# A change to a kernel

A Trainium2 kernel in raw Bass. Each change is traced through the code before it is run; then its result is given, and at the end why.

## The inputs

The reference program's inputs, by name, type and shape:

~~~text
x: float32 [6250, 128]
src: int32 [106250]
dst: int32 [106250]
edge_weight: float32 [106250]
L0_gnn_W1l: float32 [128, 128]
L0_gnn_b1l: float32 [128]
L0_gnn_W1r: float32 [128, 128]
L0_gnn_W2l: float32 [128, 128]
L0_gnn_b2l: float32 [128]
L0_gnn_W2r: float32 [128, 128]
L1_gnn_W_conv: float32 [128, 64]
L1_gnn_b_conv: float32 [64]
L1_gnn_W_lin: float32 [64, 128]
L1_gnn_b_lin: float32 [128]
L2_gnn_W1: float32 [128, 128]
L2_gnn_b1: float32 [128]
L2_gnn_W2: float32 [128, 128]
L2_gnn_b2: float32 [128]
L3_gnn_batch_ptr: int32 [11]
L3_gnn_W: float32 [3, 4, 128, 128]
L3_gnn_bias: float32 [3, 128]
L3_gnn_gamma: float32 [3, 128]
L3_gnn_beta: float32 [3, 128]
~~~

## The kernel

This version passes the check below. Parts that the changes do not touch are left out, as marked.

~~~python
import concourse.bass as bass
from concourse import mybir
from contextlib import ExitStack
F32 = mybir.dt.float32
I32 = mybir.dt.int32
ALU = mybir.AluOpType
ACT = mybir.ActivationFunctionType
P = 128
N, D, E = 6250, 128, 106250
D1 = 64
TILES = -(-N // P)
LAST = N - (TILES - 1) * P
CHUNKS = 832
STEPS = CHUNKS + TILES - 1
# ... lines 15 to 17 left out
NQ = 16
RING = 64
SUB = 8
BATCH = 4
BODY = 16
GT = 7
GROUPS = TILES // GT
PAD_DST = 1 << 20
EPS = 1e-5
HOPS = 3
LAYERS = 3
LINKS = 24
STAGES = 5
assert RING >= NQ + TILES - 1 and STEPS % (BODY) == 0 and CHUNKS % RING == 0 and TILES % GT == 0
C0 = 432
T0 = 25
TEND = 31
WALK = C0 + TEND + 1
WIDE = (TILES - T0) * P
EDGE0 = C0 * P
LANE = (CHUNKS - C0) * P // P
QS = 8
# ... lines 40 to 48 stand in the diff
    ctx = ExitStack()
    with ctx:
        def sb(name, shape, dt=F32):
            return ctx.enter_context(nc.sbuf_tensor(name, shape, dt))
        def pb(name, shape):
# ... lines 54 to 60 stand in the diff
        counts = nc.dram_tensor("counts", (TILES * P, WIDE), F32, kind="Internal").ap()
        weights = nc.dram_tensor("weights", (TILES * P, WIDE), F32, kind="Internal").ap()
        x_kept = nc.dram_tensor("x_kept", (TILES, P, D), F32, kind="Internal").ap().rearrange("t p d -> p t d")
        xres = sb("xres", [P, TILES, D])
        hcur = sb("hcur", [P, TILES, D])
        outacc = xres
        acc = sb("acc", [P, TILES, D])
        degs = sb("degs", [P, TILES, 2])
        rcnt = sb("rcnt", [P, TILES])
        dinv = sb("dinv", [P, 2, TILES])
# ... lines 71 to 76 left out
        flag = sb("flag", [1, 4])
# ... lines 78 to 80 left out
        matrix = sb("matrix", [P, 2, WIDE])
        hrow = sb("hrow", [P, 2, D])
# ... lines 83 to 86 left out
        ring = sb("ring", [P, RING, D])
# ... lines 88 to 90 left out
        zin = zz[:, 0:2 * GT, :]
        zT = zz[:, 2 * GT:4 * GT, :]
        zflat = zz[:, :, :].rearrange("p t d -> p (t d)")[:, 0:WIDE]
        tb = sb("tb", [P, GT, D])
# ... lines 95 to 99 left out
        w0 = sb("w0", [P, 4, D])
        wc = sb("wc", [P, D1])
        wlin = sb("wlin", [D1, D])
        bc = sb("bc", [D1, 1])
        w2 = sb("w2", [P, 2, D])
        w3 = sb("w3", [P, LAYERS * (HOPS + 1), D])
        rows = sb("rows", [P, len(ROWS), D])
        rows3 = sb("rows3", [P, 3, LAYERS, D])
        ident = sb("ident", [P, P])
# ... lines 109 to 124 left out
        tile_f = oflat[0:1, 3584:3584 + STEPS]
# ... lines 126 to 139 left out
        pwide = pb("pwide", [P, WIDE])
        pT = pwide[:, 0:2048]
        pO = pwide[:, 2048:3072]
# ... lines 143 to 147 left out
        landed = [sem(f"landed{q}") for q in range(NQ)]
# ... lines 149 to 155 left out
        lanes_in, p_flag, v_flag, lanes_ready, lane_staged, swept, sweep_ready, merge_ps, x_copied, kept = names(
            "lanes_in p_flag v_flag lanes_ready lane_staged swept sweep_ready merge_ps x_copied kept")
        zeroed_counts, zeroed_weights = ([sem(f"zeroed_{m}{i}") for i in range(2)] for m in ("counts", "weights"))
        acc_final = sem("acc_final")
        v_same = sem("v_same")
        acc_merged = sem("acc_merged")
        scattered = [sem(f"scattered{q}") for q in range(QS)]
        arrived = [sem(f"arrived{q}") for q in range(2)]
        pool_go, pe_go, act_go, dve_go, sp_go = names("pool_go pe_go act_go dve_go sp_go")
# ... lines 165 to 171 stand in the diff
                self.hybrid = hybrid
                self.steps = WALK if hybrid else STEPS
                self.chunks = C0 if hybrid else CHUNKS
            def step(self, a):
                return a * self.steps + (STEP0 + DEG)
            def added(self, a):
                return a * (self.steps + 1) + (ACC0 + DEG + 1)
            def built(self, a):
# ... lines 180 to 189 left out
        def zero(eng, matrix_, zeroed, go):
            def one(s, par):
                eng.dma_start(matrix_[bass.ds(s * P, P), :], zflat).then_inc(zeroed[par], 16)
# ... lines 193 to 199 left out
            eng.wait_ge(zeroed[0], TILES // 2 * 16)
            one(TILES - 1, 0)
        def wait_zeroed(eng, zeroed):
            for par in range(2):
                eng.wait_ge(zeroed[par], (TILES + 1 - par) // 2 * 16)
        def stages(eng, way, stage_of):
            for a in range(STAGES):
                stage_of(way, a, a, None)
# ... lines 208 to 213 stand in the diff
            return kind in (0, 1, "hop1")
        block = ctx.enter_context(nc.Block())
        @block.sync
        def _(sp):
            d, s, w = A["dst"], A["src"], A["edge_weight"]
            sp.wait_ge(v_nat, 3)
            for nat, a in ((dnat_i, d), (snat_i, s), (wnat, w)):
                k6 = 6 * P
# ... lines 222 to 225 left out
            sp.dma_start(xres[:, 0:TILES - 1, :],
                         A["x"][0:(TILES - 1) * P, :].rearrange("(t p) d -> p t d", p=P)).then_inc(in_x, 16)
            sp.dma_start(xres[0:LAST, TILES - 1, :], A["x"][(TILES - 1) * P:N, :]).then_inc(in_x, 16)
            sp.wait_ge(v_nat, 6)
            sp.dma_start(dst_pad.rearrange("(k p) e -> p k e", p=P), dnat).then_inc(pad_out, 16)
            sp.dma_start(wgt_pad.rearrange("(k p) e -> p k e", p=P), wnat).then_inc(pad_out, 16)
            sp.dma_start(src_pad.rearrange("(k p) e -> p k e", p=P), snat).then_inc(pad_out, 16)
            sp.dma_start(first_dst[:, :], d[EDGE0:EDGE0 + 1].rearrange("(p e) -> p e", p=1)).then_inc(lanes_in, 16)
            sp.wait_ge(pad_out, 48)
            for to, pad, by in ((l_dst, dst_pad, 0), (l_dst2, dst_pad, LAP), (l_src, src_pad, 0), (l_wgt, wgt_pad, 0)):
# ... lines 236 to 242 stand in the diff
                def dense(way, a, kind, layer):
                    if way.hybrid:
                        m = weights if layer is not None else counts
                        mv_ = m.rearrange("(s p) n -> p s n", p=P)
                        if kind == 0:
                            for q in range(QS):
                                sp.wait_ge(scattered[q], LAP * 32)
                            sp.wait_ge(x_copied, 16)
                        else:
                            sp.wait_ge(table_done, a * (GROUPS * 16))
# ... lines 253 to 275 stand in the diff
                        sp.dma_start(x_kept, hcur[:, :, :]).then_inc(kept, 16)
                stages(sp, way, dense)
                total = STAGES + LAYERS * HOPS
                sp.wait_ge(tb_ready, total * GROUPS)
                sp.dma_start(xres[:, :, :], x_kept).then_inc(kept, 16)
                for g in range(GROUPS):
                    sp.wait_ge(tb_ready, total * GROUPS + g + 1)
                    lo, hi = g * GT, (g + 1) * GT
                    n = GT if hi < TILES else GT - 1
                    sp.dma_start(out_v[:, lo:lo + n, :], tb[:, 0:n, :]).then_inc(out_done, 16)
                    if n < GT:
                        sp.dma_start(out[(TILES - 1) * P:N, :], tb[0:LAST, GT - 1, :]).then_inc(out_done, 16)
# ... lines 288 to 291 left out
        def _(pool):
# ... lines 293 to 296 left out
            pool.memset(ident[:, :], 0.0).then_inc(g_const, 1)
# ... lines 298 to 307 left out
            def scatter(which, m, rounds, first):
                for par in range(2):
                    before = which * LAP + rounds * 2 + par
                    pool.wait_ge(lane_staged, before + 1)
                    for q in range(QS):
                        if not first or par:
                            pool.wait_ge(scattered[q], before * 16)
                            pool.wait_ge(scattered[(q + 1) % QS], before * 16)
                        pool.sem_inc(pool_go, 1)
                        pool.indirect_dma_start(
                            out=m.rearrange("s (n a) -> (s n) a", a=1),
                            out_offset=bass.IndirectOffsetOnAxis(ap=lane_i[:, par, q:q + 1], axis=0),
# ... lines 320 to 330 left out
            def gather(way, a, kind, layer):
                if kind == 0:
                    pool.wait_ge(v_tabs, 1)
                    pool.wait_ge(x_copied, 16)
                else:
                    pool.wait_ge(table_done, a * (GROUPS * 16))
                    pool.sem_inc(pool_go, 1)
                def lap(it, n, lag=False):
                    for s in range(0, n, SUB):
                        pool.wait_ge(pe_step, way.step(a) + it * RING + (s + SUB - NQ))
                        if s % NQ == 0:
                            pool.wait_ge(idx_staged, a * (way.chunks // NQ) + it * (RING // NQ) + (s // NQ + 1))
                        pool.sem_inc(pool_go, 1)
                        for c in range(s, s + SUB):
# ... lines 345 to 351 stand in the diff
                with pool.Fori(0, laps) as it:
                    lap(it, RING)
                if rest:
                    lap(laps, rest, way.hybrid)
            ways(pool, "pool", whole)
        @block.scalar
        def _(act):
            for i, n in enumerate(SQUARE):
                act.dma_start(wraw[:, i, :], A[n]).then_inc(in_w, 16)
            act.dma_start(wc[:, :], A["L1_gnn_W_conv"]).then_inc(in_w, 16)
            act.dma_start(wlin[:, :], A["L1_gnn_W_lin"]).then_inc(in_w, 16)
            act.dma_start(bc[:, :], A["L1_gnn_b_conv"].rearrange("(n a) -> n a", a=1)).then_inc(in_w, 16)
            act.dma_start(w2[:, 0, :], A["L2_gnn_W1"]).then_inc(in_w, 16)
            act.dma_start(w2[:, 1, :], A["L2_gnn_W2"]).then_inc(in_w, 16)
            act.dma_start(w3[:, :, :], A["L3_gnn_W"].rearrange("l k i o -> i (l k) o")).then_inc(in_w, 16)
# ... lines 367 to 372 left out
            def whole(way):
                if way.hybrid:
# ... lines 375 to 378 left out
                    def stage_round(which, r, par, first):
                        if not first:
                            for q in range(QS):
                                act.wait_ge(scattered[q], (which * LAP + par - 1) * 16 + r * 32)
                            act.sem_inc(act_go, 1)
# ... lines 384 to 386 left out
                        act.activation(lane_v[:, par:par + 1, :], (wgt_v if which else ones_v)[:, this, :],
                                       ACT.Copy).then_inc(lane_staged, 1)
# ... lines 389 to 397 left out
                with act.Fori(0, GROUPS) as g:
                    root(act, g + (3 + LAYERS) * GROUPS)
            def dense(way, a, kind, layer):
                if kind == 0:
                    act.wait_ge(v_tabs, 1)
                    wait_zeroed(act, zeroed_weights)
                def quarter(it, q):
                    act.wait_ge(pe_step, way.step(a) + it * RING + ((q + 1) * NQ - RING))
# ... lines 406 to 423 stand in the diff
                    for j in range(GT):
                        ins = act.activation(zin[:, j, :], acc[:, bass.ds(g * GT + j, 1), :], ACT.Copy,
                                             scale=scale[:, bass.ds(g * GT + j, 1)])
                    if uses_h(kind):
                        ins = act.activation(zin[:, GT:2 * GT, :], (xres if kind == 0 else hcur)[:, bass.ds(g * GT, GT), :],
                                             ACT.Copy)
                    ins.then_inc(z_ready, 1)
                def transposed(g):
                    act.wait_ge(zt_ps, a * GROUPS + g + 1)
                    act.sem_inc(act_go, 1)
                    for lo in range(0, n, 4):
                        hi = min(lo + 4, n)
                        last = act.activation(zT[:, lo:hi, :].rearrange("p t n -> p (t n)"),
                                              pT[:, lo * P:hi * P], ACT.Copy)
                    last.then_inc(zt_ready, 1)
                def hidden(g):
                    if kind == 2:
                        act.wait_ge(h64_ps, g + 1)
                        act.sem_inc(act_go, 1)
                        for lo, hi in ((0, 4), (4, 7)):
                            last = act.activation(zT[0:D1, GT + lo:GT + hi, :].rearrange("p t n -> p (t n)"),
                                                  pT[0:D1, lo * P:hi * P], ACT.Relu, bias=bc[:, :])
                        last.then_inc(h64_ready, 1)
                def norm(g):
                    first = {1: 0, 2: 1, 4: 2}.get(kind)
                    if first is not None:
# ... lines 450 to 462 stand in the diff
                    hidden(g + 1)
                transposed(GROUPS - 1)
                norm(GROUPS - 2)
                hidden(GROUPS - 1)
                norm(GROUPS - 1)
            def root(act, n):
                act.wait_ge(var_ready, n + 1)
                act.sem_inc(act_go, 1)
# ... lines 471 to 473 left out
        def _(pe):
# ... lines 475 to 480 left out
            for s in range(CG):
                n = min(P, STEPS - s * P)
                for k in range(CG):
                    last = pe.matmul(pT[0:n, 1024 + s:1025 + s], ge[:, k, s * P:s * P + n], ones[:, 0:1],
                                     start=(k == 0), stop=(k == CG - 1))
            last.then_inc(p_tabs, 1)
            pe.wait_ge(v_nat, 6)
            for k in range(CG):
                last = pe.transpose(pO[:, k * P:(k + 1) * P], snat[:, k, :], ident[:, :])
            last.then_inc(p_tabs, 1)
            pe.wait_ge(in_w, 16 * (10 + len(ROWS) + 3))
            for i in range(4):
                last = pe.transpose(pstep[0][:, i * P:(i + 1) * P], wraw[:, i, :], ident[:, :])
            last.then_inc(p_tabs, 1)
# ... lines 495 to 497 left out
            for k in range(CG):
                last = pe.transpose(pT[:, k * P:(k + 1) * P], dstep[:, k, :], ident[:, :])
            last.then_inc(p_tabs, 1)
            for k in range(CG):
                last = pe.transpose(pT[:, 1024 + k * P:1024 + (k + 1) * P], wstep[:, k, :], ident[:, :])
            last.then_inc(p_tabs, 1)
# ... lines 504 to 506 left out
            with pe.Fori(0, STEPS // BODY) as it:
                for j in range(BODY):
                    if j % BATCH == 0:
                        pe.wait_ge(hot_ready, it * (BODY // BATCH) + (j // BATCH + 1))
                        pe.sem_inc(pe_go, 1)
                        pe.wait_ge(acc_done, it * BODY + (ACC0 + j - (BATCH - 1)))
                        pe.sem_inc(pe_go, 1)
# ... lines 514 to 517 left out
            def step(way, a, it, j, gathers, lag):
                if j % BATCH == 0:
                    pe.wait_ge(hot_ready, way.built(a) + it * (BODY // BATCH) + (j // BATCH + 1))
                    pe.wait_ge(acc_done, way.added(a) + it * BODY + (j - (BATCH - 1)))
                if gathers:
                    pe.wait_ge(landed[j], (a * (way.chunks // NQ) + it + (0 if lag else 1)) * 16)
                pe.sem_inc(pe_go, 1)
                slot = pe.snap(slots[j], min_val=0, max_val=RING - 1)
                pe.matmul(pstep[j // BATCH % 2][:, j % BATCH * D:(j % BATCH + 1) * D], hot[:, j, :],
                          ring[:, bass.ds(slot, 1), :], start=True, stop=True).then_inc(pe_step, 1)
            def load_slots(it):
# ... lines 529 to 554 stand in the diff
                    pe.wait_ge(post_done, a * GROUPS + 1)
                    pe.wait_ge(arrived[0], (a * (SWEEP + 1) + 1) * 32)
                    pe.sem_inc(pe_go, 1)
                    for b in range(6):
# ... lines 559 to 612 stand in the diff
            V = nc.vector
            count = [0]
            def link(ins):
                count[0] += 1
                ins.then_inc(v_chain, 1)
                dve.wait_ge(v_chain, count[0])
            V.memset(xres[:, TILES - 1, :], 0.0)
# ... lines 620 to 622 left out
            V.memset(zflat, 0.0).then_inc(v_nat, 1)
            V.memset(chunk_idx[:, :], 0)
            dve.sem_inc(post_done, 1)
# ... lines 626 to 640 left out
            for k in range(CG):
                last = V.tensor_scalar(ge[:, k, :], step_f, cf[:, k:k + 1], None, ALU.is_ge)
            last.then_inc(p_walk, 1)
            dve.wait_ge(p_tabs, 1)
            half = STEPS // 2
# ... lines 646 to 671 left out
            link(V.tensor_scalar(l_src, l_src, float(PAD_SRC), float(WIDE), ALU.add, ALU.mult))
            link(V.tensor_copy(l_ci, l_dst))
            link(V.tensor_copy(l_si, l_src))
            link(V.tensor_tensor(l_idx, l_ci, l_si, ALU.add))
            dve.sem_inc(lanes_ready, 1)
            dve.wait_ge(p_flag, 1)
            link(V.tensor_copy(flag[:, 0:1], first_dst[:, :]))
            link(V.tensor_scalar(flag[:, 1:2], flag[:, 0:1], float(T0 * P), None, ALU.is_ge))
            link(V.tensor_scalar(flag[:, 2:3], flag[:, 0:1], float((TEND + 1) * P), None, ALU.is_lt))
# ... lines 681 to 688 stand in the diff
            link(V.tensor_tensor(base_col[:, :], number[:, :], chunk_col[:, :], ALU.subtract))
            link(V.tensor_scalar(base_col[:, :], base_col[:, :], float(P), None, ALU.mult))
            dve.wait_ge(walk_dma, 16 * 2 * CG)
            for k in range(CG):
                last = V.tensor_scalar(dstep[:, k, :], dstep[:, k, :], base_col[:, k:k + 1], None, ALU.subtract)
            last.then_inc(v_walk, 1)
            dve.wait_ge(p_tabs, 2)
            V.tensor_copy(src_idx[:, :], pO[:, 0:CG * P])
# ... lines 697 to 710 left out
            def walk_start(weighted):
                for j in range(2 * BATCH):
                    ins = build(0, j, weighted)
                    if j % BATCH == BATCH - 1:
                        ins.then_inc(hot_ready, 1)
            def walk(stepped, added, lo, hi, weighted, to_all, width):
                with dve.Fori(lo, hi) as it:
                    for q in range(0, BODY, 4):
                        dve.load(tiles[q % 8:q % 8 + 4], tile_row[0:1, bass.ds(it * BODY + q, 4)])
                        for j in range(q, q + BATCH):
                            ins = build(it, j + 2 * BATCH, weighted)
                            if j % BATCH == BATCH - 1:
                                ins.then_inc(hot_ready, 1)
                            tile = dve.snap(tiles[j % 8], min_val=0, max_val=TILES - 1)
                            if j == q:
                                dve.wait_ge(pe_step, stepped + it * BODY + (j + BATCH))
                            dve.wait_ge(acc_done, added + it * BODY + (j + 1))
                            dve.sem_inc(dve_go, 1)
                            to = to_all[:, bass.ds(tile, 1), :]
                            c = j % BATCH * width
                            V.tensor_tensor(to, to, pstep[j // BATCH % 2][:, c:c + width].rearrange("p (a d) -> p a d", a=1),
                                            ALU.add).then_inc(acc_done, 1)
                dve.wait_ge(acc_done, added + (hi * BODY + 1))
                dve.sem_inc(dve_go, 1)
# ... lines 735 to 754 left out
            degrees()
            def whole(way):
                if way.hybrid:
                    link(V.tensor_tensor(dst_rel[:, C0:WALK], dst_rel[:, C0:WALK], tail_mask[:, :], ALU.add))
                stages(dve, way, dense)
                final()
            def dense(way, a, kind, layer):
# ... lines 762 to 767 stand in the diff
                if kind in (1, 2, 4, "hop2"):
                    row = rows3[:, 0, bass.ds(layer, 1), :] if kind == "hop2" else rows[:, kind:kind + 1, :]
                    V.tensor_tensor(xres[:, :, :], xres[:, :, :], row.broadcast_to([P, TILES, D]), ALU.add)
                bodies = way.steps // BODY
                walk(way.step(a), way.added(a), 0, MERGE if way.hybrid else bodies, weighted, acc, D)
                if way.hybrid:
                    dve.wait_ge(merge_ps, a + 1)
                    dve.sem_inc(dve_go, 1)
                    V.tensor_tensor(acc[:, T0:TILES, :], acc[:, T0:TILES, :],
# ... lines 777 to 783 stand in the diff
                after = None if kind == 0 else dinv[:, 0, :] if kind in (1, 2, 3) else dinv[:, 1, :]
                def tile(g, j):
                    return bass.ds(g * GT + j, 1)
                def tiles_of(g):
                    return bass.ds(g * GT, GT)
                def passed_on(g):
                    if kind in ("hop1", "hop2"):
                        dve.wait_ge(tb_free, a * GROUPS + g + 1)
                        dve.sem_inc(dve_go, 1)
                        for j in range(GT):
                            ins = V.tensor_scalar(tb[:, j, :], acc[:, tile(g, j), :], scale[:, tile(g, j)],
                                                  after[:, tile(g, j)], ALU.mult, ALU.mult)
                        ins.then_inc(tb_ready, 1)
                def finished(g):
                    G = a * GROUPS + g
                    links = [0]
                    def chained(ins):
                        links[0] += 1
                        ins.then_inc(v_group, 1)
                        dve.wait_ge(v_group, G * LINKS + links[0])
                        dve.sem_inc(dve_go, 1)
                    sl = tiles_of(g)
                    dve.wait_ge(o_ps, G + 1)
                    dve.sem_inc(dve_go, 1)
                    po = pO[:, 0:GT * P].rearrange("p (t d) -> p t d", t=GT)
                    if kind == "hop1":
                        V.tensor_tensor(outacc[:, sl, :], po, hcur[:, sl, :], ALU.add).then_inc(post_done, 1)
                    elif kind == "hop2":
                        V.tensor_tensor(outacc[:, sl, :], outacc[:, sl, :], po, ALU.add).then_inc(post_done, 1)
                    elif kind in (0, 3):
                        chained(V.tensor_tensor(t[:, :, :], po, rows[:, kind:kind + 1, :].broadcast_to([P, GT, D]), ALU.add))
                        dve.sem_inc(post_done, 1)
                        if kind == 0:
                            V.tensor_scalar(hcur[:, sl, :], t[:, :, :], 0.0, None, ALU.max).then_inc(tb_ready, 1)
                        else:
                            for j in range(GT):
                                ins = V.tensor_scalar(acc[:, tile(g, j), :], t[:, j, :], 0.0, after[:, tile(g, j)],
                                                      ALU.max, ALU.mult)
                            ins.then_inc(tb_ready, 1)
                    else:
                        chained(V.tensor_tensor(t[:, :, :], po, (outacc if kind == "hop3" else xres)[:, sl, :], ALU.add))
                        dve.sem_inc(post_done, 1)
                        first = {1: 0, 2: 1, 4: 2}.get(kind)
                        n = first * GROUPS + g if first is not None else (layer + 3) * GROUPS + g
                        if kind == "hop3":
                            moments(n, chained)
                            gamma, beta = (rows3[:, i, bass.ds(layer, 1), :] for i in (1, 2))
                            for j in range(GT):
                                ins = V.scalar_tensor_tensor(t[:, j, :], t[:, j, :], mv[:, j, 0:1], gamma, ALU.subtract, ALU.mult)
                            chained(ins)
                            for j in range(GT):
                                ins = V.scalar_tensor_tensor(t[:, j, :], t[:, j, :], rstd[:, j:j + 1], beta, ALU.mult, ALU.add)
                            chained(ins)
                            V.tensor_scalar(hcur[:, sl, :], t[:, :, :], 0.0, None, ALU.max)
# ... lines 838 to 844 stand in the diff
                        else:
# ... lines 846 to 857 stand in the diff
                    dve.wait_ge(post_done, G + 2)
# ... lines 859 to 867 stand in the diff
            def moments(n, chained):
                for j in range(GT):
                    ins = V.bn_stats(stats[:, j, :], t[:, j, :])
                chained(ins)
                for j in range(GT):
                    ins = V.bn_aggr(mv[:, j, :], stats[:, j, :])
                chained(ins)
# ... lines 875 to 877 left out
                dve.sem_inc(dve_go, 1)
                chained(V.reciprocal(rstd[:, :], sd[:, :]))
            def normalise(n, chained, to):
                moments(n, chained)
                for j in range(GT):
                    ins = V.tensor_scalar(to(j), t[:, j, :], mv[:, j, 0:1], rstd[:, j:j + 1], ALU.subtract, ALU.mult)
                chained(ins)
            def final():
# ... lines 886 to 888 left out
                with dve.Fori(0, GROUPS) as g:
                    G = g + total * GROUPS
                    def chained(ins):
                        start[0] += 1
                        ins.then_inc(v_group, 1)
                        dve.wait_ge(v_group, G * LINKS + start[0])
                        dve.sem_inc(dve_go, 1)
# ... lines 896 to 898 left out
                    dve.sem_inc(dve_go, 1)
# ... lines 900 to 921 left out
~~~

## The check

Each version is built for the chip and then run in the instruction-level simulator with its race detector on. The run must end, and the outputs must be finite and agree with the reference within bounds. A version can fail by a data race, a semaphore race, a deadlock, NaN or inf, wrong values, a read of memory that it has not written, or a refusal by the build. The simulator fills memory that was never written with NaN and refuses most reads of bytes that still belong to an earlier tile.

## Change 1, to the kernel above

~~~diff
--- before.py
+++ after.py
@@ -40,9 +40,11 @@
 LAP = LANE // QS
 PAD_SRC = N + 10
 LAG = 24
-MERGE = 26
-SWEEP = 24
-assert WALK % (BODY) == 0 and C0 % NQ == 0 and WIDE == 3072 and 2 * SWEEP + 1 == TILES and LANE % QS == 0
+FAST = 16
+SWEEP = 20
+MERGE = 22
+EARLY = {0: 23, 1: 24, 2: 25}
+assert WALK % (BODY) == 0 and C0 % NQ == 0 and WIDE == 3072 and FAST // 4 * 10 + (SWEEP - FAST) * 2 + 1 == TILES and LANE % QS == 0
 ROWS = ["L0_gnn_b1l", "L0_gnn_b2l", "L1_gnn_b_lin", "L2_gnn_b1", "L2_gnn_b2"]
 SQUARE = ["L0_gnn_W1l", "L0_gnn_W1r", "L0_gnn_W2l", "L0_gnn_W2r"]
 def program(nc, A, out):
@@ -54,7 +56,7 @@
             return ctx.enter_context(nc.psum_tensor(name, shape, F32))
         def sem(name):
             return ctx.enter_context(nc.semaphore(name))
-        table = nc.dram_tensor("table", (TILES * P, D), F32, kind="Internal").ap()
+        tables = [nc.dram_tensor(f"table{i}", (TILES * P, D), F32, kind="Internal").ap() for i in range(2)]
         dst_pad = nc.dram_tensor("dst_pad", (CG * P, P), F32, kind="Internal").ap()
         wgt_pad = nc.dram_tensor("wgt_pad", (CG * P, P), F32, kind="Internal").ap()
         src_pad = nc.dram_tensor("src_pad", (CG * P, P), F32, kind="Internal").ap()
@@ -165,7 +167,7 @@
         DEG = STEPS
         ACC0 = BATCH
         STEP0 = RING
-        table_v = table.rearrange("(t p) d -> p t d", p=P)
+        tables_v = [table.rearrange("(t p) d -> p t d", p=P) for table in tables]
         out_v = out[0:(TILES - 1) * P, :].rearrange("(t p) d -> p t d", p=P)
         class Way:
             def __init__(self, hybrid):
@@ -208,6 +210,10 @@
             with eng.Fori(0, LAYERS) as layer:
                 for k in range(HOPS):
                     stage_of(way, layer * HOPS + (STAGES + k), "hop" + str(k + 1), layer)
+        def reads(kind):
+            return kind % 2 if isinstance(kind, int) else int(kind[3]) % 2
+        def writes(kind):
+            return 1 - reads(kind) if kind != "hop3" else reads(kind)
         def scale_of(kind):
             return rcnt[:, :] if kind in (0, 1) else dinv[:, 0, :] if kind in (2, 3, 4) else dinv[:, 1, :]
         def uses_h(kind):
@@ -236,7 +242,7 @@
                 flat_pad = pad.rearrange("c e -> (c e)")
                 sp.dma_start(to, flat_pad[EDGE0 + by:EDGE0 + by + LANE * P].rearrange("(p t) -> p t", p=P)).then_inc(lanes_in, 16)
             sp.wait_ge(in_x, 32)
-            sp.dma_start(table_v, xres[:, :, :]).then_inc(x_copied, 16)
+            sp.dma_start(tables_v[0], xres[:, :, :]).then_inc(x_copied, 16)
             wait_zeroed(sp, zeroed_counts)
             zero(sp, weights, zeroed_weights, sp_go)
             def whole(way):
@@ -253,23 +259,26 @@
                             sp.sem_inc(sp_go, 1)
                         def load(s, slot):
                             sp.dma_start(matrix[:, slot, :], mv_[:, bass.ds(s, 1), :]).then_inc(arrived[slot], 16)
-                            sp.dma_start(hrow[:, slot, :], table_v[:, bass.ds(s, 1), :]).then_inc(arrived[slot], 16)
+                            sp.dma_start(hrow[:, slot, :], tables_v[reads(kind)][:, bass.ds(s, 1), :]).then_inc(arrived[slot], 16)
                         load(0, 0)
                         load(1, 1)
-                        with sp.Fori(0, SWEEP - 1) as it:
+                        with sp.Fori(0, TILES // 2 - 1) as it:
                             for s in (2, 3):
                                 sp.wait_ge(swept, a * TILES + it * 2 + (s - 1))
                                 sp.sem_inc(sp_go, 1)
                                 load(it * 2 + s, s % 2)
-                        sp.wait_ge(swept, a * TILES + (2 * SWEEP - 1))
+                        sp.wait_ge(swept, a * TILES + (TILES - 2))
                         sp.sem_inc(sp_go, 1)
-                        load(2 * SWEEP, 0)
+                        load(TILES - 1, 0)
+                    if kind == "hop3":
+                        sp.wait_ge(acc_final, a * (len(EARLY) + 1) + (len(EARLY) + 1))
+                        sp.sem_inc(sp_go, 1)
                     with sp.Fori(0, GROUPS) as g:
                         sp.wait_ge(tb_ready, a * GROUPS + g + 1)
                         sp.sem_inc(sp_go, 1)
-                        rows_ = {0: hcur, 1: acc, 2: acc, 3: acc}.get(kind)
+                        rows_ = {0: hcur, 1: acc, 2: acc, 3: acc, "hop3": acc}.get(kind)
                         rows_ = tb[:, :, :] if rows_ is None else rows_[:, bass.ds(g * GT, GT), :]
-                        sp.dma_start(table_v[:, bass.ds(g * GT, GT), :], rows_).then_inc(table_done, 16)
+                        sp.dma_start(tables_v[writes(kind)][:, bass.ds(g * GT, GT), :], rows_).then_inc(table_done, 16)
                         sp.wait_ge(table_done, (a * GROUPS + g + 1) * 16)
                         sp.sem_inc(tb_free, 1)
                     if kind == 4:
@@ -345,7 +354,7 @@
                             if lag and c >= NQ:
                                 pool.wait_ge(landed[c % NQ], (a * (way.chunks // NQ) + it * (RING // NQ) + c // NQ) * 16)
                                 pool.sem_inc(pool_go, 1)
-                            pool.indirect_dma_start(out=ring[:, c, :], out_offset=None, in_=table[:, :],
+                            pool.indirect_dma_start(out=ring[:, c, :], out_offset=None, in_=tables[reads(kind)][:, :],
                                                     in_offset=bass.IndirectOffsetOnAxis(ap=stage[:, c:c + 1], axis=0)
                                                     ).then_inc(landed[c % NQ], 16)
                 laps, rest = divmod(way.chunks, RING)
@@ -406,18 +415,23 @@
                     act.sem_inc(act_go, 1)
                     act.activation(stage[:, q * NQ:(q + 1) * NQ], src_idx[:, bass.ds(it * RING + q * NQ, NQ)],
                                    ACT.Copy).then_inc(idx_staged, 1)
-                laps, rest = divmod(way.chunks, RING)
-                with act.Fori(0, laps) as it:
-                    for q in range(RING // NQ):
-                        quarter(it, q)
-                for q in range(rest // NQ):
-                    quarter(laps, q)
+                quarters = RING // NQ
                 if way.hybrid:
-                    act.wait_ge(swept, a * TILES + TILES)
-                    act.sem_inc(act_go, 1)
-                    for b in range(0, WIDE, 512):
-                        last = act.activation(zflat[:, b:b + 512], pwide[:, b:b + 512], ACT.Copy)
-                    last.then_inc(sweep_ready, 1)
+                    with act.Fori(0, SWEEP // quarters) as it:
+                        for q in range(quarters):
+                            quarter(it, q)
+                    for k in range(SWEEP, C0 // NQ):
+                        if k == SWEEP + quarters - 1:
+                            act.wait_ge(swept, a * TILES + TILES)
+                            act.sem_inc(act_go, 1)
+                            for b in range(0, WIDE, 512):
+                                last = act.activation(zflat[:, b:b + 512], pwide[:, b:b + 512], ACT.Copy)
+                            last.then_inc(sweep_ready, 1)
+                        quarter(k // quarters, k % quarters)
+                else:
+                    with act.Fori(0, way.chunks // RING) as it:
+                        for q in range(quarters):
+                            quarter(it, q)
                 n = 2 * GT if uses_h(kind) else GT
                 scale = scale_of(kind)
                 def scaled(g):
@@ -450,13 +464,22 @@
                         root(act, first * GROUPS + g)
                     if kind == "hop3":
                         root(act, (layer + 3) * GROUPS + g)
-                act.wait_ge(acc_final, a + 1)
-                act.sem_inc(act_go, 1)
-                scaled(0)
-                transposed(0)
-                scaled(1)
-                hidden(0)
-                with act.Fori(0, GROUPS - 2) as g:
+                def final_sums(count):
+                    act.wait_ge(acc_final, a * (len(EARLY) + 1) + count)
+                    act.sem_inc(act_go, 1)
+                lo = len(EARLY) if way.hybrid else 0
+                for g in range(lo):
+                    final_sums(g + 1)
+                    scaled(g)
+                    transposed(g)
+                    hidden(g)
+                    norm(g)
+                final_sums(len(EARLY) + 1)
+                scaled(lo)
+                transposed(lo)
+                scaled(lo + 1)
+                hidden(lo)
+                with act.Fori(lo, GROUPS - 2) as g:
                     transposed(g + 1)
                     scaled(g + 2)
                     norm(g)
@@ -529,26 +552,29 @@
                 for q in range(0, BODY, 4):
                     pe.load(slots[q:q + 4], slot_row[0:1, bass.ds(it * (BODY) + q, 4)])
             def walk(way, a, gathers, lo, hi, lag=False):
+                if lo >= hi:
+                    return
                 with pe.Fori(lo, hi) as it:
                     load_slots(it)
                     for j in range(BODY):
                         step(way, a, it, j, gathers, lag)
-            def both(way, a, it, last):
-                load_slots(it)
+            def both(way, a, first, bodies, half, count, last=False):
                 done = 0
-                for m in range(12):
-                    b = m % 6
+                for m in range(6 * count):
+                    b, k = m % 6, m // 6
                     if b == 0:
-                        slot = 1 - m // 6
-                        times = a * SWEEP + it + 1 if slot else a * (SWEEP + 1) + it + 2
+                        slot = 1 - k % 2
+                        times = a * (TILES // 2) + half + (k // 2 + 1) if slot else a * (TILES // 2 + 1) + half + (k // 2 + 2)
                         pe.wait_ge(arrived[slot], times * 32)
                         pe.sem_inc(pe_go, 1)
                     mm = pe.matmul(pwide[:, b * 512:(b + 1) * 512], hrow[:, slot, :],
-                                   matrix[:, slot, b * 512:(b + 1) * 512], start=False, stop=last and m >= 6)
+                                   matrix[:, slot, b * 512:(b + 1) * 512], start=False, stop=last and k == count - 1)
                     if b == 5:
                         mm.then_inc(swept, 1)
-                    while done < (m + 1) * 16 // 12:
-                        step(way, a, it, done, True, False)
+                    while done < (m + 1) * BODY * bodies // (6 * count):
+                        if done % BODY == 0:
+                            load_slots(first + done // BODY)
+                        step(way, a, first + done // BODY, done % BODY, True, False)
                         done += 1
             def dense(way, a, kind, layer):
                 if way.hybrid:
@@ -559,54 +585,64 @@
                         mm = pe.matmul(pwide[:, b * 512:(b + 1) * 512], hrow[:, 0, :],
                                        matrix[:, 0, b * 512:(b + 1) * 512], start=True, stop=False)
                     mm.then_inc(swept, 1)
-                    with pe.Fori(0, SWEEP - 1) as it:
-                        both(way, a, it, False)
-                    both(way, a, SWEEP - 1, True)
-                    walk(way, a, True, LAG, MERGE - 1, True)
+                    with pe.Fori(0, FAST // 4) as it:
+                        both(way, a, it * 4, 4, it * 5, 10)
+                    with pe.Fori(FAST, SWEEP - 1) as it:
+                        both(way, a, it, 1, it + (FAST // 4 * 5 - FAST), 2)
+                    both(way, a, SWEEP - 1, 1, TILES // 2 - 1, 2, last=True)
+                    walk(way, a, True, SWEEP, MERGE - 1)
                     pe.wait_ge(sweep_ready, a + 1)
                     pe.sem_inc(pe_go, 1)
                     for j in range(TILES - T0):
                         mm = pe.transpose(pwide[:, j * P:(j + 1) * P], zflat[:, j * P:(j + 1) * P], ident[:, :])
                     mm.then_inc(merge_ps, 1)
-                    walk(way, a, True, MERGE - 1, C0 // NQ + 1, True)
+                    at = MERGE - 1
+                    for g, bodies in EARLY.items():
+                        walk(way, a, True, at, min(bodies, LAG))
+                        walk(way, a, True, max(at, LAG), bodies, lag=True)
+                        group(way, a, kind, layer, g)
+                        at = bodies
+                    walk(way, a, True, at, C0 // NQ + 1, lag=True)
                     walk(way, a, False, C0 // NQ + 1, WALK // NQ)
                 else:
                     walk(way, a, True, 0, CHUNKS // NQ)
                     walk(way, a, False, CHUNKS // NQ, STEPS // NQ)
+                with pe.Fori(len(EARLY) if way.hybrid else 0, GROUPS) as g:
+                    group(way, a, kind, layer, g)
+            def group(way, a, kind, layer, g):
                 n = 2 * GT if uses_h(kind) else GT
-                with pe.Fori(0, GROUPS) as g:
-                    pe.wait_ge(z_ready, a * GROUPS + g + 1)
+                pe.wait_ge(z_ready, a * GROUPS + g + 1)
+                pe.sem_inc(pe_go, 1)
+                for j in range(n):
+                    last = pe.transpose(pT[:, j * P:(j + 1) * P], zin[:, j, :], ident[:, :])
+                last.then_inc(zt_ps, 1)
+                pe.wait_ge(zt_ready, a * GROUPS + g + 1)
+                pe.wait_ge(post_done, a * GROUPS + g + 1)
+                pe.sem_inc(pe_go, 1)
+                if kind == 2:
+                    zf = zT[:, 0:GT, :].rearrange("p t n -> p (t n)")
+                    for lo, hi in ((0, 512), (512, GT * P)):
+                        last = pe.matmul(pT[0:D1, lo:hi], wc[:, :], zf[:, lo:hi], start=True, stop=True)
+                    last.then_inc(h64_ps, 1)
+                    pe.wait_ge(h64_ready, g + 1)
                     pe.sem_inc(pe_go, 1)
-                    for j in range(n):
-                        last = pe.transpose(pT[:, j * P:(j + 1) * P], zin[:, j, :], ident[:, :])
-                    last.then_inc(zt_ps, 1)
-                    pe.wait_ge(zt_ready, a * GROUPS + g + 1)
-                    pe.wait_ge(post_done, a * GROUPS + g + 1)
-                    pe.sem_inc(pe_go, 1)
-                    if kind == 2:
-                        zf = zT[:, 0:GT, :].rearrange("p t n -> p (t n)")
-                        for lo, hi in ((0, 512), (512, GT * P)):
-                            last = pe.matmul(pT[0:D1, lo:hi], wc[:, :], zf[:, lo:hi], start=True, stop=True)
-                        last.then_inc(h64_ps, 1)
-                        pe.wait_ge(h64_ready, g + 1)
-                        pe.sem_inc(pe_go, 1)
-                    for j in range(GT):
-                        o = pO[:, j * P:(j + 1) * P]
-                        z, h = zT[:, j, :], zT[:, GT + j, :]
-                        if kind in (0, 1):
-                            last = pe.matmul(o, z, w0[:, 2 * kind, :], start=True, stop=False)
-                            last = pe.matmul(o, h, w0[:, 2 * kind + 1, :], start=False, stop=True)
-                        elif kind == 2:
-                            last = pe.matmul(o, zT[0:D1, GT + j, :], wlin[:, :], start=True, stop=True)
-                        elif kind in (3, 4):
-                            last = pe.matmul(o, z, w2[:, kind - 3, :], start=True, stop=True)
-                        else:
-                            k = int(kind[3])
-                            if k == 1:
-                                pe.matmul(o, h, w3[:, bass.ds(layer * (HOPS + 1), 1), :], start=True, stop=False)
-                            last = pe.matmul(o, z, w3[:, bass.ds(layer * (HOPS + 1) + k, 1), :],
-                                             start=(k != 1), stop=True)
-                    last.then_inc(o_ps, 1)
+                for j in range(GT):
+                    o = pO[:, j * P:(j + 1) * P]
+                    z, h = zT[:, j, :], zT[:, GT + j, :]
+                    if kind in (0, 1):
+                        last = pe.matmul(o, z, w0[:, 2 * kind, :], start=True, stop=False)
+                        last = pe.matmul(o, h, w0[:, 2 * kind + 1, :], start=False, stop=True)
+                    elif kind == 2:
+                        last = pe.matmul(o, zT[0:D1, GT + j, :], wlin[:, :], start=True, stop=True)
+                    elif kind in (3, 4):
+                        last = pe.matmul(o, z, w2[:, kind - 3, :], start=True, stop=True)
+                    else:
+                        k = int(kind[3])
+                        if k == 1:
+                            pe.matmul(o, h, w3[:, bass.ds(layer * (HOPS + 1), 1), :], start=True, stop=False)
+                        last = pe.matmul(o, z, w3[:, bass.ds(layer * (HOPS + 1) + k, 1), :],
+                                         start=(k != 1), stop=True)
+                last.then_inc(o_ps, 1)
             ways(pe, "pe", lambda way: stages(pe, way, dense))
         @block.vector
         def _(dve):
@@ -681,8 +717,9 @@
             link(V.tensor_scalar(flag[:, 3:4], pstep[1][0:1, 0:1], 0.5, None, ALU.is_lt))
             link(V.tensor_tensor(flag[:, 1:2], flag[:, 1:2], flag[:, 2:3], ALU.mult))
             link(V.tensor_tensor(flag[:, 1:2], flag[:, 1:2], flag[:, 3:4], ALU.mult))
-            link(V.tensor_scalar(flag[:, 2:3], tile_f[:, LAG * BODY:LAG * BODY + 1], float(BODY), None, ALU.is_ge))
-            link(V.tensor_tensor(flag[:, 1:2], flag[:, 1:2], flag[:, 2:3], ALU.mult))
+            for body, tile in [(LAG, BODY)] + [(b, (g + 1) * GT) for g, b in EARLY.items()]:
+                link(V.tensor_scalar(flag[:, 2:3], tile_f[:, body * BODY:body * BODY + 1], float(tile), None, ALU.is_ge))
+                link(V.tensor_tensor(flag[:, 1:2], flag[:, 1:2], flag[:, 2:3], ALU.mult))
             link(V.memset(flag_i[:, :], 0))
             link(V.tensor_copy(flag_i[:, 0:1], flag[:, 1:2]))
             dve.sem_inc(v_flag, 1)
@@ -762,6 +799,9 @@
                 if kind in (2, 3, 4):
                     dve.sem_inc(acc_done, 1)
                 else:
+                    if kind == "hop1":
+                        dve.wait_ge(table_done, a * (GROUPS * 16))
+                        dve.sem_inc(dve_go, 1)
                     V.memset(acc[:, :, :], 0.0).then_inc(acc_done, 1)
                 weighted = layer is not None
                 walk_start(weighted)
@@ -777,7 +817,6 @@
                                     pwide[:, :].rearrange("p (t d) -> p t d", d=D), ALU.add).then_inc(acc_merged, 1)
                     dve.wait_ge(acc_merged, a + 1)
                     dve.sem_inc(dve_go, 1)
-                    walk(way.step(a), way.added(a), MERGE, bodies, weighted, acc, D)
                 if kind == "hop1":
                     dve.wait_ge(kept, 16)
                 scale = scale_of(kind)
@@ -838,7 +877,11 @@
                         else:
                             new = hcur if kind == 4 else xres
                             normalise(n, chained, lambda j: new[:, tile(g, j), :])
-                        if kind in (1, 2):
+                        if kind == "hop3":
+                            for j in range(GT):
+                                ins = V.tensor_scalar(acc[:, tile(g, j), :], t[:, j, :], 0.0, after[:, tile(g, j)],
+                                                      ALU.max, ALU.mult)
+                        elif kind in (1, 2):
                             for j in range(GT):
                                 ins = V.tensor_scalar(acc[:, tile(g, j), :], new[:, tile(g, j), :],
                                                       after[:, tile(g, j)], None, ALU.mult)
@@ -846,12 +889,8 @@
                             dve.wait_ge(tb_free, G + 1)
                             dve.sem_inc(dve_go, 1)
                             for j in range(GT):
-                                if kind == "hop3":
-                                    ins = V.tensor_scalar(tb[:, j, :], t[:, j, :], 0.0, after[:, tile(g, j)],
-                                                          ALU.max, ALU.mult)
-                                else:
-                                    ins = V.tensor_scalar(tb[:, j, :], new[:, tile(g, j), :], after[:, tile(g, j)],
-                                                          None, ALU.mult)
+                                ins = V.tensor_scalar(tb[:, j, :], new[:, tile(g, j), :], after[:, tile(g, j)],
+                                                      None, ALU.mult)
                         ins.then_inc(tb_ready, 1)
                     if kind not in ("hop1", "hop2"):
                         dve.wait_ge(tb_ready, G + 1)
@@ -859,9 +898,19 @@
                     dve.sem_inc(dve_go, 1)
                     dve.sem_inc(v_group, LINKS - links[0])
                     assert links[0] < LINKS
-                dve.sem_inc(acc_final, 1)
-                passed_on(0)
-                with dve.Fori(0, GROUPS - 1) as g:
+                lo, at = 0, MERGE
+                if way.hybrid:
+                    for g, upto in EARLY.items():
+                        walk(way.step(a), way.added(a), at, upto, weighted, acc, D)
+                        dve.sem_inc(acc_final, 1)
+                        passed_on(g)
+                        finished(g)
+                        at = upto
+                    walk(way.step(a), way.added(a), at, bodies, weighted, acc, D)
+                    lo = len(EARLY)
+                dve.sem_inc(acc_final, len(EARLY) + 1 - lo)
+                passed_on(lo)
+                with dve.Fori(lo, GROUPS - 1) as g:
                     passed_on(g + 1)
                     finished(g)
                 finished(GROUPS - 1)
~~~

### Trace

1. Hunks in order.
 - Constants: `FAST`, `SWEEP` 20, `MERGE` 22, `EARLY`, and the row-count assert.
 - `table` becomes `tables[0..1]` in DRAM, with `tables_v`, `reads`, `writes`.
 - SP: hrow loads and table writes choose a table; hop3 waits on `acc_final` and sends `acc`.
 - Pool: the gather source is `tables[reads(kind)]`.
 - ACT: 27 index quarters with the pwide→zflat copy between them; early groups before the group loop.
 - PE: `both` covers several bodies; `group` becomes a function, called between walks.
 - DVE: three more flag tests; `table_done` wait before hop1's memset; hop3 writes `acc`; walk split by groups.

2. Sizes. TILES 49, GROUPS 7, WALK 464 (29 bodies), C0/NQ 27. The assert gives 16//4*10 + 4*2 + 1 = 49. The new storage is DRAM only, so SBUF does not grow in the printed lines.

3. Sweep rows in `both`. The first fast trip has half 0: k=0 takes slot 1 with times a*24+1 (row 1), k=1 takes slot 0 with a*25+2 (row 2), k=9 is row 10. Trip it=1, half 5: slot 1 times 6, the sixth odd row, is row 11. The slow loop at it=16 has half 16+(20-16)=20, giving row 41. The last call, half 23, takes rows 47 and 48. SP loads 25 rows into slot 0 and 24 into slot 1, each adding 32, which matches. Reload of a slot waits for its sweep: row 48 waits `swept` a*49+47, so row 46 is done.

4. Steps in `both`. Fast: m=59 gives 60*64//60 = 64 steps, four bodies; slow: 12*16//12 = 16. `load_slots` runs whenever `done % BODY == 0`, before that body's snaps. The first-row matmuls have start=True in all six banks; others accumulate, and stop falls on row 48 in every bank. The walk's start=True matmuls go to `pstep`, not to `pwide`, so they clear no bits of the sweep; the Trainium skill (PSUM) says such a clear is per bank and quadrant.

5. Can ACT's quarters deadlock with the sweep? Quarter k needs relative `pe_step` 16(k-3). Quarters 20, 21, 22 need 272, 288, 304. Then ACT waits for all 49 sweeps; PE finishes those with body 19, 320 steps, needing only quarters up to 19. PE walks body 20 and waits for `sweep_ready`. ACT copies, signals, then quarter 23 needs 320. No cycle.

6. Does quarter 26 come before group 0 on both sides? It is it=6, q=2: 384+48-64 = 368. PE's walks before group 0 are (21,23), so 23*16 = 368 steps are done. Exactly reached, and ACT goes on to `final_sums(1)`. Those 368 steps waited on `landed` without lag, so gathers that used quarter 22's index slots have finished before its overwrite.

7. DVE against PE. DVE walks 0..21, merges after `merge_ps`, then walks body 22, signals and calls `finished(0)`. PE can run eight steps of body 22 from hot slots already built, then needs DVE to merge; `merge_ps` precedes that, so it proceeds. PE group 0 follows body 22, group 1 body 23, group 2 body 24; DVE stops at 23, 24, 25. Both agree. PE's remainder is (25,28) with lag, then (28,29) without gathers.

8. Lag. Bodies through 23 wait for their own chunk; pool chunk 376 needs pe_step 368, available before group 0. Lag starts at body 24, under the unchanged test tile ≥ 16. Body 27 waits `landed` 27 per lane, so every gather has landed before the walk ends.

9. Is group g final at its stop? The flag requires tile at step 368 ≥ 7, at 384 ≥ 14, at 400 ≥ 21. The merge adds tiles 25 and up and precedes all three. If a test fails, the other way runs. The later adds therefore touch no tile whose `acc` was scaled or rewritten.

10. Shared scratch. Early transposes write `pT` in pwide while the merge might still read it, and `scaled(0)` writes zin over zflat. Chain: PE transposes → `merge_ps` → DVE merge → `dve.wait_ge(acc_merged, a + 1)` → `acc_final` → ACT → `z_ready` → PE. Both are ordered. During early groups PE walks only `pstep`; DVE's read of pO is guarded by `post_done`.

11. Tables. Kinds 0–4 read 0,1,0,1,0 and write 1,0,1,0,1; hop1 reads 1 and writes 0, hop2 reads 0 and writes 1, hop3 reads 1 and writes 1. The following hop1 reads 1. Early writes go to the unread table everywhere but hop3. Does hop3 overwrite rows still gathered? `sp.wait_ge(acc_final, a * (len(EARLY) + 1) + (len(EARLY) + 1))` waits for the fourth increment, after the last add, hence after all landings by step 8. Table 1 is fully written by stage 0's seven groups before stage 1 reads it, through `table_done`.

12. Does that SP wait block hop3's early groups? They no longer wait for `tb_free`; they write `acc` tiles and `tb_ready` only. Kind 4, hop1 and hop2 do wait on `tb_free`, and their SP is past row loads by body 19, with no extra wait. Thus no cycle.

13. `acc` as hop3's DMA source. The next hop1 memsets all of `acc`; the added `dve.wait_ge(table_done, a * (GROUPS * 16))` covers all seven DMAs. Kinds 2, 3, 4 add into `acc` only after gathers that waited for table_done. hop2 and hop3 follow stages whose source was `tb`.

14. Counts. Hybrid gives 3+1 `acc_final`, the other way 4; ACT's final wait is 4 in both. ACT's tail starts scaled(3), scaled(4), loops g=3,4, ends at 6; DVE does 3..5 then 6; PE does 3..6. ACT's early norm(g) needs DVE moments, which need only o_ps of that g. zin reuse follows `zt_ps`; zT reuse follows PE's next transposes, and the Trainium skill (TensorE) says matmuls complete in program order.

15. Same-engine DVE order around early groups: walk ends by waiting acc_done; finished ends with a `post_done` wait, and for kinds other than hop1 and hop2 a `tb_ready` wait before it. Hop1's write to `outacc` still follows `dve.wait_ge(kept, 16)`. Unprinted lines may overlay setup buffers, which cannot be judged here.

16. Weighing. No fault is left standing. The riskiest access is hop3 rewriting the table it gathers from, closed by SP's wait for the fourth `acc_final`; next is quarter 26's exact 368. A pass is expected.

Verdict before the run: it passes the check (chance of passing: 84 in 100).

### Result

The version failed with a data race.

~~~text
RaceCondition: Single-core race (core 0)
WRITE(matrix) without proper synchronization with prior op READ(matrix) which is PE instruction #2828, but this WRITE is only synchronized with PE instructions through #2827. The current op is SDMA packets on HWDGE queue of SP (qSPDynamicHW) engines 0,1,2,3,4,5,6,7,8,9,10,11,12,13,14,15 (#174 on engine 0).
Prior Instruction I-14916 :  PE Matmult out=[dt.float32@pwide_set:[[3072, 128], [1, 512]]] in=[dt.float32@matrix_set:[[6144, 128], [1, 512]], dt.float32@hrow_set:[[256, 128], [1, 128]]] start_tensor_calc=True stop_tensor_calc=False tile_size=(128, 128) tile_position=(0, 0) 
Current Instruction I-205 :  SP DMACopy out=[dt.float32@matrix_set:[[6144, 128], [1, 3072]]] in=[dt.float32@counts_set:[[3072, 128], [1, 3072]]] queue=qSPDynamicHW mode=Copy oob_is_err=True cce_op=AluOpType.bypass single_packet=False ant_dge_precooked=True  update:S[arrived0]+=16
~~~

## Trying a fix

SP's DMA of row 0 of `counts` into slot 0 of `matrix` is ordered only through PE #2827, while PE #2828, a first-row matmul (start True), reads that slot. PE's guard is `pe.wait_ge(arrived[0], (a * (SWEEP + 1) + 1) * 32)`, which the change did not edit. Each stage loads slot 0 25 times, 32 per load. With `SWEEP` 24 the wait asked for a*25+1 loads; the change's `SWEEP` 20 makes it a*21+1. At stage 1 it asks 22*32 = 704, but stage 0 left 800, so PE reads before `load(0, 0)` lands; 832 is needed. Of PE's `arrived` waits, step 3 recounted only those in `both`. The repair must restore 25 loads per stage here; `SWEEP` must stay 20 for the walks. The printed `both` waits and `swept` counts already use `TILES`.

~~~diff
--- before.py
+++ after.py
@@ -580,5 +580,5 @@
                 if way.hybrid:
                     pe.wait_ge(post_done, a * GROUPS + 1)
-                    pe.wait_ge(arrived[0], (a * (SWEEP + 1) + 1) * 32)
+                    pe.wait_ge(arrived[0], (a * (TILES // 2 + 1) + 1) * 32)
                     pe.sem_inc(pe_go, 1)
                     for b in range(6):
~~~

`TILES // 2 + 1` is 25, so every stage's first row waits for its own two DMAs into `matrix` and `hrow`; the next load of slot 0 still follows `swept`, so no uncounted increment can race. SP's first load depends only on the previous stage's table writes, so no cycle is added. The remaining risk is a fault in later stages that this race hid, chiefly hop3 sending `acc`, or an overlay in left-out lines. Chance of passing: 85 in 100.

The patched version passed the check.

The run confirms that the first-row wait was the fault and that none hidden behind it fails this check; the patched version was not run on a chip. The patch cures it: PE now waits for the load it reads, and `FAST`, `SWEEP` and `EARLY` stay. The forecast's "depends only on the previous stage's table writes" fails for kind 0, whose first load waits on `scattered` and `x_copied`.

## Why change 1 failed

A wait on a cumulative semaphore guards a read of what the current stage loads only if its count exceeds what earlier stages left. Before the change, the assert `2 * SWEEP + 1 == TILES` tied `SWEEP + 1` to slot 0's loads, and the new assert dropped that tie. `post_done` covers only DVE's use of the previous output. On a chip PE could multiply the previous stage's row 48, or partly landed data.

The trace in hindsight. Step 3 is where the check fell short. It counted the waits inside `both` and SP's 25 and 24 loads, then judged of them "which matches", but never evaluated the wait before `both`. Step 4 named the first-row matmuls only for their start flag.

That line stands only in the printed kernel, between two hunks of the diff, while the constants hunk alters `SWEEP`. Step 3's own figures, 25 rows in slot 0 and `a*25+2` for row 2, show that row 0 needs `a*25+1`. Step 16's "No fault is left standing" is therefore false: it ranked hop3's table rewrite as the riskiest access, though row 0's read had no effective wait from the second stage on. Step 12's "only" leaves out that hop3's groups also write `t` and `hcur`, which did not bear on this failure. Of the deciding counts, those of steps 5, 6 and 14 hold.

To carry over. When a change gives an existing constant a new value or meaning, recompute every remaining use of it, including unchanged lines that no hunk of the diff shows. For a cumulative semaphore, evaluate each wait at the second stage against the total the first stage left.
